# A change to a kernel

A Trainium2 kernel in Tile. Each change is traced through the code before it is run; then its result is given, and at the end why.

## The inputs

From the reference program:

~~~python
kernel_name = 'mk_hybrid_d2_jaxref_r8_948e2f'
~~~

The reference program's inputs, by name, type and shape:

~~~text
L0_attn_a_x: float32 [2, 1024, 128]
L0_attn_a_query_proj: float32 [16, 64, 128]
L0_attn_a_key_proj: float32 [128, 64]
L0_attn_a_value_proj: float32 [128, 64]
L0_attn_a_output_proj: float32 [128, 16, 64]
L0_attn_b_w_q: float32 [16, 64, 128]
L0_attn_b_w_k: float32 [16, 64, 128]
L0_attn_b_w_v: float32 [16, 64, 128]
L0_attn_b_w_o: float32 [128, 1024]
L0_ffn_weight: float32 [128, 128]
L0_ffn_bias: float32 [128]
L1_attn_a_Wq: float32 [128, 16, 64]
L1_attn_a_Wkv_down: float32 [128, 32]
L1_attn_a_Wk_up: float32 [32, 16, 64]
L1_attn_a_Wv_up: float32 [32, 16, 64]
L1_attn_a_Wout: float32 [16, 64, 128]
L1_attn_b_Q_w: float32 [16, 128, 64]
L1_attn_b_Q_b: float32 [16, 64]
L1_attn_b_K_w: float32 [16, 128, 64]
L1_attn_b_K_b: float32 [16, 64]
L1_attn_b_V_w: float32 [16, 128, 64]
L1_attn_b_V_b: float32 [16, 64]
L1_attn_b_O_w: float32 [16, 64, 128]
L1_attn_b_O_b: float32 [128]
L1_ffn_router: float32 [128, 8]
L1_ffn_experts_gate: float32 [8, 128, 64]
L1_ffn_experts_up: float32 [8, 128, 64]
L1_ffn_experts_down: float32 [8, 64, 128]
L1_ffn_shared_gate: float32 [128, 128]
L1_ffn_shared_up: float32 [128, 128]
L1_ffn_shared_down: float32 [128, 128]
~~~

## The kernel

This version passes the check below.

~~~python
from collections import deque
from contextlib import ExitStack
import concourse.bass as bass
import concourse.tile as tile
from concourse import mybir
from concourse.masks import make_identity
from concourse._compat import with_exitstack
F32 = mybir.dt.float32
BF16 = mybir.dt.bfloat16
I32 = mybir.dt.int32
AF = mybir.ActivationFunctionType
ALU = mybir.AluOpType
AX = mybir.AxisListType
PSUM = bass.MemoryType.PSUM
P = 128
B, S, D = 2, 1024, 128
NT = S // P
H, DH = 16, 64
NPAIR = H // 2
QB = 512
NQB = S // QB
TPB = QB // P
AB = 256
NAB = S // AB
TPA = AB // P
NE, DE = 8, 64
LD = 32
MXB = 32
NEG = -float(2.0**100)
SCALE = 1.0 / 8.0
@with_exitstack
def kernel_body(ctx: ExitStack, tc: tile.TileContext, a: dict, out: bass.AP):
    nc = tc.nc
    const = ctx.enter_context(tc.tile_pool(name="const", bufs=1))
    wpool = ctx.enter_context(tc.tile_pool(name="attn_w", bufs=1))
    xpool = ctx.enter_context(tc.tile_pool(name="x", bufs=1))
    lnp = ctx.enter_context(tc.tile_pool(name="ln", bufs=1))
    work = ctx.enter_context(tc.tile_pool(name="work", bufs=2))
    small = ctx.enter_context(tc.tile_pool(name="small", bufs=4))
    qkp = ctx.enter_context(tc.tile_pool(name="qk", bufs=2))
    attp = ctx.enter_context(tc.tile_pool(name="att", bufs=3))
    probp = ctx.enter_context(tc.tile_pool(name="prob", bufs=2))
    probTp = ctx.enter_context(tc.tile_pool(name="probT", bufs=1))
    ps_s = ctx.enter_context(tc.tile_pool(name="ps_s", bufs=2, space=PSUM))
    ps_av = ctx.enter_context(tc.tile_pool(name="ps_av", bufs=1, space=PSUM))
    ps_m = ctx.enter_context(tc.tile_pool(name="ps_m", bufs=3, space=PSUM))
    x_sb = []
    for b in range(B):
        xb = xpool.tile([P, NT, D], F32, tag=f"x{b}", name=f"x{b}")
        for g in range(NT // TPB):
            nc.sync.dma_start(
                out=xb[:, g * TPB : (g + 1) * TPB, :],
                in_=a["x"][b, g * QB : (g + 1) * QB, :].rearrange("(t p) d -> p t d", p=P),
            )
        x_sb.append(xb)
    def load_attn(names):
        w = {}
        for key, src in names.items():
            ap = a[src]
            if key == "wo":
                t = wpool.tile([P, NPAIR, D], F32, tag="wo", name=f"wo_{src}")
                nc.sync.dma_start(out=t, in_=ap.rearrange("(c p) d -> p c d", p=P))
            elif key == "wk2":
                t = wpool.tile([D, 2, DH], F32, tag=key, name=f"{key}_{src}")
                for h in range(2):
                    nc.sync.dma_start(out=t[:, h, :], in_=ap)
            else:
                t = wpool.tile(list(ap.shape), F32, tag=key, name=f"{key}_{src}")
                nc.sync.dma_start(out=t, in_=ap)
            w[key] = t
        return w
    w_names = [
        {"wk2": "l0a_wk", "wv1": "l0a_wv", "wq": "l0a_wq"},
        {"wq": "l0b_wq", "wk": "l0b_wk", "wv": "l0b_wv"},
        None,
        {"wq": "l1b_wq", "wk": "l1b_wk", "wv": "l1b_wv"},
    ]
    wo_names = ["l0a_wo", "l0b_wo", "l1a_wo", "l1b_wo"]
    weights = {0: load_attn(w_names[0])}
    wo = {0: load_attn({"wo": wo_names[0]})["wo"]}
    ident = const.tile([P, P], F32, tag="ident", name="ident")
    make_identity(nc, ident)
    stats = {}
    def norms(b, nm):
        mv = small.tile([P, NT, 2], F32, tag="bmv", name=f"bmv_{nm}", bufs=2)
        va = small.tile([P, NT], F32, tag="lnva", name=f"lnva_{nm}", bufs=2)
        y = small.tile([P, NT], F32, tag="lny", name=f"lny_{nm}", bufs=2)
        t2 = small.tile([P, NT], F32, tag="lnt", name=f"lnt_{nm}", bufs=2)
        stats[nm] = mv, y
        for g in range(NQB):
            st = small.tile([P, TPB, nc.vector.BN_STATS_DIM], F32, tag="bst", name=f"bst_{nm}_{g}")
            for t in range(TPB):
                nc.vector.bn_stats(out=st[:, t, :], in_=x_sb[b][:, g * TPB + t, :])
                nc.vector.bn_aggr(out=mv[:, g * TPB + t, :], in_=st[:, t, :])
                if t % 2:
                    yield
        nc.vector.tensor_scalar(out=va, in0=mv[:, :, 1], scalar1=1e-5, scalar2=None, op0=ALU.add)
        nc.vector.tensor_scalar(
            out=t2.bitcast(I32), in0=va.bitcast(I32), scalar1=1, scalar2=None,
            op0=ALU.arith_shift_right,
        )
        nc.vector.tensor_scalar(
            out=y.bitcast(I32), in0=t2.bitcast(I32), scalar1=-1.0, scalar2=float(0x5F3759DF),
            op0=ALU.mult, op1=ALU.add,
        )
        for _ in range(3):
            nc.gpsimd.tensor_tensor(out=t2, in0=y, in1=y, op=ALU.mult)
            nc.gpsimd.tensor_tensor(out=t2, in0=t2, in1=va, op=ALU.mult)
            nc.gpsimd.tensor_scalar(
                out=t2, in0=t2, scalar1=-0.5, scalar2=1.5, op0=ALU.mult, op1=ALU.add
            )
            nc.gpsimd.tensor_tensor(out=y, in0=y, in1=t2, op=ALU.mult)
            yield
    def normed(b, g, nm):
        mv, y = stats[nm]
        xn = lnp.tile([P, TPB, D], F32, tag="xn", name=f"xn_{nm}_{g}")
        for t in range(TPB):
            n = g * TPB + t
            nc.vector.tensor_scalar(
                out=xn[:, t, :], in0=x_sb[b][:, n, :], scalar1=mv[:, n, 0:1],
                scalar2=y[:, n : n + 1], op0=ALU.subtract, op1=ALU.mult,
            )
        return xn
    def add_bias(b, g, bias):
        xt = group(b, g)
        nc.gpsimd.tensor_tensor(
            out=xt, in0=xt, in1=bias.unsqueeze(1).to_broadcast([P, TPB, D]), op=ALU.add
        )
    def transpose_into(xT, xn, nm):
        pt = ps_m.tile([P, QB], F32, tag="pm", name=f"pt_{nm}")
        for t in range(TPB):
            nc.tensor.transpose(pt[:, t * P : (t + 1) * P], xn[:, t, :], ident)
        nc.scalar.copy(xT, pt)
    def group(b, g):
        return x_sb[b][:, g * TPB : (g + 1) * TPB, :]
    def mx_round(src, n, nm):
        nb = n // MXB
        blk = src.rearrange("p (c k) -> p c k", k=MXB)
        sc = small.tile([P, QB // MXB], F32, tag="mxs", name=f"mxs_{nm}")
        rs = small.tile([P, QB // MXB], F32, tag="mxr", name=f"mxr_{nm}")
        nc.vector.tensor_reduce(
            out=sc[:, :nb], in_=blk, axis=AX.X, op=ALU.max, apply_absolute_value=True
        )
        nc.vector.tensor_scalar(
            out=sc[:, :nb], in0=sc[:, :nb], scalar1=1.0 / 7.5, scalar2=1e-30,
            op0=ALU.mult, op1=ALU.max,
        )
        nc.vector.reciprocal(out=rs[:, :nb], in_=sc[:, :nb])
        yield None
        def tmp(k):
            return work.tile([P, QB], F32, tag="f512", name=f"mx{k}_{nm}", bufs=6)[:, :n]
        y, m, t, r = tmp("y"), tmp("m"), tmp("t"), tmp("r")
        nc.vector.tensor_tensor(
            out=y.rearrange("p (c k) -> p c k", k=MXB), in0=blk,
            in1=rs[:, :nb].unsqueeze(2).to_broadcast([P, nb, MXB]), op=ALU.mult,
        )
        nc.vector.tensor_scalar(
            out=m.bitcast(I32), in0=y.bitcast(I32), scalar1=0x7F800000, scalar2=None,
            op0=ALU.bitwise_and,
        )
        yield None
        nc.vector.tensor_scalar(out=m, in0=m, scalar1=1.0, scalar2=None, op0=ALU.max)
        big = 1.5 * 2.0**20
        nc.vector.scalar_tensor_tensor(out=t, in0=m, scalar=big, in1=y, op0=ALU.mult, op1=ALU.add)
        yield None
        nc.vector.scalar_tensor_tensor(out=r, in0=m, scalar=-big, in1=t, op0=ALU.mult, op1=ALU.add)
        nc.vector.tensor_tensor(out=t, in0=r, in1=y, op=ALU.subtract)
        yield None
        nc.vector.scalar_tensor_tensor(out=t, in0=t, scalar=16.0, in1=m, op0=ALU.mult, op1=ALU.is_ge)
        nc.vector.scalar_tensor_tensor(out=t, in0=t, scalar=0.125, in1=m, op0=ALU.mult, op1=ALU.mult)
        yield None
        nc.vector.tensor_tensor(out=r, in0=r, in1=t, op=ALU.subtract)
        nc.vector.tensor_tensor(
            out=y.rearrange("p (c k) -> p c k", k=MXB), in0=r.rearrange("p (c k) -> p c k", k=MXB),
            in1=sc[:, :nb].unsqueeze(2).to_broadcast([P, nb, MXB]), op=ALU.mult,
        )
        yield y
    ffn_wT = const.tile([P, D], F32, tag="ffn_wT", name="ffn_wT")
    def quantize_weight():
        for wd in mx_round(ffn_w, D, "w"):
            yield
        pw = ps_m.tile([P, QB], F32, tag="pm", name="pw")
        nc.tensor.transpose(pw[:, :D], wd, ident)
        nc.scalar.copy(ffn_wT, pw[:, :D])
        yield
    def dense_group(nm, b, g, last):
        k = f"{nm}{b}{g}"
        xt = group(b, g)
        xn = normed(b, g, f"{nm}{b}")
        add_bias(b, g, ffn_bias)
        yield
        for xd in mx_round(xn.rearrange("p t d -> p (t d)"), QB, k):
            yield
        xT = lnp.tile([P, QB], F32, tag="xTf", name=f"xT_{k}")
        transpose_into(xT, xd.rearrange("p (t d) -> p t d", d=D), k)
        yield
        po = ps_m.tile([P, TPB, D], F32, tag="pm", name=f"po_{k}")
        for t in range(TPB):
            nc.tensor.matmul(
                po[:, t, :], lhsT=xT[:, t * P : (t + 1) * P], rhs=ffn_wT, start=True, stop=True
            )
        nc.vector.tensor_tensor(out=xt, in0=xt, in1=po, op=ALU.add)
        yield
    def moe_group(nm, b, g, last):
        k = f"{nm}{b}{g}"
        xt = group(b, g)
        xT = lnp.tile([P, QB], F32, tag="xTf", name=f"xT_{k}")
        xn = normed(b, g, f"{nm}{b}")
        yield
        transpose_into(xT, xn, k)
        yield
        pr = ps_m.tile([P, TPB, NE], F32, tag="pm", name=f"pr_{k}")
        for t in range(TPB):
            nc.tensor.matmul(
                pr[:, t, :], lhsT=xT[:, t * P : (t + 1) * P], rhs=m_router, start=True, stop=True
            )
        mx = small.tile([P, TPB], F32, tag="rmx", name=f"rmx_{k}")
        nc.vector.tensor_reduce(out=mx, in_=pr, axis=AX.X, op=ALU.max)
        pb = small.tile([P, TPB, NE], F32, tag="rpb", name=f"rpb_{k}")
        nc.vector.tensor_tensor(
            out=pb, in0=pr, in1=mx.unsqueeze(2).to_broadcast([P, TPB, NE]), op=ALU.subtract
        )
        nc.scalar.activation(pb, pb, AF.Exp)
        yield
        sm = small.tile([P, TPB], F32, tag="rsm", name=f"rsm_{k}")
        nc.vector.tensor_reduce(out=sm, in_=pb, axis=AX.X, op=ALU.add)
        nc.vector.reciprocal(out=sm, in_=sm)
        nc.vector.tensor_tensor(
            out=pb, in0=pb, in1=sm.unsqueeze(2).to_broadcast([P, TPB, NE]), op=ALU.mult
        )
        yield
        pe = pb.unsqueeze(3).to_broadcast([P, TPB, NE, NE])
        pj = pb.unsqueeze(2).to_broadcast([P, TPB, NE, NE])
        gt = work.tile([P, TPB, NE, NE], F32, tag="rgt", name=f"rgt_{k}", bufs=1)
        eq = work.tile([P, TPB, NE, NE], F32, tag="req", name=f"req_{k}", bufs=1)
        nc.vector.tensor_tensor(out=gt, in0=pj, in1=pe, op=ALU.is_gt)
        nc.vector.tensor_tensor(out=eq, in0=pj, in1=pe, op=ALU.is_equal)
        nc.vector.tensor_tensor(
            out=eq, in0=eq, in1=lower.unsqueeze(1).to_broadcast([P, TPB, NE, NE]), op=ALU.mult
        )
        yield
        nc.vector.tensor_tensor(out=gt, in0=gt, in1=eq, op=ALU.add)
        rank = small.tile([P, TPB, NE], F32, tag="rrk", name=f"rrk_{k}")
        nc.vector.tensor_reduce(out=rank, in_=gt, axis=AX.X, op=ALU.add)
        coef = small.tile([P, TPB, NE], F32, tag="rcf", name=f"rcf_{k}")
        nc.vector.scalar_tensor_tensor(
            out=coef, in0=rank, scalar=1.5, in1=pb, op0=ALU.is_lt, op1=ALU.mult
        )
        yield
        pc = ps_m.tile([NE, QB], F32, tag="pm", name=f"pc_{k}")
        for t in range(TPB):
            nc.tensor.transpose(pc[:, t * P : (t + 1) * P], coef[:, t, :], ident)
        coefT = work.tile([NE, QB], F32, tag="cfT", name=f"cfT_{k}", bufs=1)
        nc.scalar.copy(coefT, pc)
        yield
        hid = []
        for c in range(NE // 2 + 1):
            wg = m_gate[:, c * P : (c + 1) * P] if c < NE // 2 else m_sgate
            wu = m_up[:, c * P : (c + 1) * P] if c < NE // 2 else m_sup
            gg = ps_m.tile([P, QB], F32, tag="pm", name=f"gg_{k}_{c}")
            nc.tensor.matmul(gg, lhsT=wg, rhs=xT, start=True, stop=True)
            sg = work.tile([P, QB], F32, tag="t512", name=f"sg_{k}_{c}")
            nc.scalar.activation(sg, gg, AF.Tanh, scale=0.5)
            nc.vector.scalar_tensor_tensor(
                out=sg, in0=sg, scalar=1.0, in1=gg, op0=ALU.add, op1=ALU.mult
            )
            yield
            uu = ps_m.tile([P, QB], F32, tag="pm", name=f"uu_{k}_{c}")
            nc.tensor.matmul(uu, lhsT=wu, rhs=xT, start=True, stop=True)
            hc = work.tile([P, QB], F32, tag="f512", name=f"hid_{k}_{c}", bufs=6)
            nc.vector.scalar_tensor_tensor(
                out=hc, in0=sg, scalar=0.5, in1=uu, op0=ALU.mult, op1=ALU.mult
            )
            hid.append(hc)
            if c < NE // 2:
                cb = ps_m.tile([P, QB], F32, tag="pm", name=f"cb_{k}_{c}")
                nc.tensor.matmul(
                    cb, lhsT=sel[:, c].rearrange("e h d -> e (h d)"), rhs=coefT,
                    start=True, stop=True,
                )
                nc.vector.tensor_tensor(out=hc, in0=hc, in1=cb, op=ALU.mult)
            yield
        po = ps_m.tile([P, TPB, D], F32, tag="pm", name=f"po_{k}")
        for t in range(TPB):
            for c in range(NE // 2 + 1):
                nc.tensor.matmul(
                    po[:, t, :], lhsT=hid[c][:, t * P : (t + 1) * P],
                    rhs=m_down[:, c, :] if c < NE // 2 else m_sdown,
                    start=(c == 0), stop=(c == NE // 2),
                )
            if t % 2:
                yield
        nc.vector.tensor_tensor(out=xt, in0=xt, in1=po, op=ALU.add)
        if last:
            nc.sync.dma_start(
                out=out[b, g * QB : (g + 1) * QB, :].rearrange("(t p) d -> p t d", p=P), in_=xt
            )
        yield
    layers = [
        dict(nm="a", causal=False, kind="shared", ffn=dense_group, fnm="f"),
        dict(nm="b", causal=True, kind="full", ffn=dense_group, fnm="g"),
        dict(nm="c", causal=True, kind="latent", ffn=moe_group, fnm="m"),
        dict(nm="d", causal=True, kind="bias", ffn=moe_group, fnm="n"),
    ]
    xTs, kvs, qT, kT, vs = {}, {}, {}, {}, {}
    ROWS = [slice(h * DH, (h + 1) * DH) for h in range(2)]
    QUARTERS = [slice(r * LD, (r + 1) * LD) for r in range(4)]
    def absorb():
        wq = const.tile([D, NPAIR, 2, 2, LD], F32, tag="c_wqk", name="c_wqk")
        for h in range(2):
            ph = ps_m.tile([P, NPAIR, 2, LD], F32, tag="pm", name=f"pwqk_{h}")
            for p in range(NPAIR):
                nc.tensor.matmul(
                    ph[:, p].rearrange("d r c -> d (r c)"), lhsT=c_wqT[ROWS[h], p, :],
                    rhs=c_wkT[ROWS[h], p].rearrange("k r c -> k (r c)"), start=True, stop=True,
                )
            nc.scalar.copy(wq[:, :, h], ph)
            yield
        weights[2] = {"wq": wq.rearrange("d p h r c -> d (p h r c)")}
        wo[2] = const.tile([P, NPAIR, D], F32, tag="c_wvo", name="c_wvo")
        n = NPAIR // 2
        for hf in range(2):
            for h in range(2):
                ph = ps_m.tile([P, n, D], F32, tag="pm", name=f"pwvo_{hf}{h}")
                for p in range(n):
                    nc.tensor.matmul(
                        ph[ROWS[h], p, :],
                        lhsT=c_wvT[ROWS[h], hf * n + p].rearrange("k r c -> k (r c)"),
                        rhs=c_wo[ROWS[h], hf * n + p, :], start=True, stop=True,
                    )
                nc.scalar.copy(wo[2][ROWS[h], hf * n : (hf + 1) * n], ph[ROWS[h]])
                yield
    def start_batch(li, b):
        L, w = layers[li], weights.get(li)
        k = f"{L['nm']}{b}"
        xT = lnp.tile([P, S], F32, tag="xT", name=f"xT_{k}", bufs=2)
        yield from norms(b, k)
        for g in range(NQB):
            xn = normed(b, g, k)
            if L["kind"] == "bias":
                add_bias(b, g, b_o)
            yield
            transpose_into(xT[:, g * QB : (g + 1) * QB], xn, f"{k}_{g}")
            yield
        xTs[li, b] = kvs[li, b] = xT
        if L["kind"] == "latent":
            lT = work.tile([P, S], F32, tag="latT", name=f"latT_{k}", bufs=2)
            for hf in range(NQB):
                pl = ps_m.tile([P, QB], F32, tag="pm", name=f"pl_{k}_{hf}")
                cols = slice(hf * QB, (hf + 1) * QB)
                nc.tensor.matmul(
                    pl, lhsT=wkvd.rearrange("d r c -> d (r c)"), rhs=xT[:, cols],
                    start=True, stop=True,
                )
                nc.scalar.copy(lT[:, cols], pl)
                yield
            lat = work.tile([P, NT, LD], F32, tag="lat", name=f"lat_{k}", bufs=2)
            pl = ps_m.tile([P, NT, LD], F32, tag="pm", name=f"pl_{k}")
            for t in range(NT):
                nc.tensor.matmul(
                    pl[:, t, :], lhsT=xT[:, t * P : (t + 1) * P], rhs=wkvd[:, 0, :],
                    start=True, stop=True,
                )
            nc.scalar.copy(lat, pl)
            yield
            for p in range(NPAIR):
                kT[li, b, p], vs[li, b, p] = lT, lat
        if L["kind"] == "shared":
            kk = qkp.tile([P, S], F32, tag="k", name=f"k_{k}")
            for hf in range(NQB):
                pk = ps_m.tile([P, QB], F32, tag="pm", name=f"pk_{k}_{hf}")
                cols = slice(hf * QB, (hf + 1) * QB)
                nc.tensor.matmul(
                    pk, lhsT=w["wk2"].rearrange("p h d -> p (h d)"), rhs=xT[:, cols],
                    start=True, stop=True,
                )
                nc.scalar.copy(kk[:, cols], pk)
                yield
            v = qkp.tile([P, NT, 2, DH], F32, tag="v", name=f"v_{k}")
            pv = ps_m.tile([P, NT, DH], F32, tag="pm", name=f"pv_{k}")
            for t in range(NT):
                nc.tensor.matmul(
                    pv[:, t, :], lhsT=xT[:, t * P : (t + 1) * P], rhs=w["wv1"],
                    start=True, stop=True,
                )
            nc.scalar.copy(v[:, :, 0, :], pv)
            nc.vector.tensor_copy(v[:, :, 1, :], pv)
            yield
            for p in range(NPAIR):
                kT[li, b, p], vs[li, b, p] = (kk, kk), v
    def exchange(o, i):
        for h in range(2):
            nc.sync.dma_start(out=o[ROWS[h], :], in_=i[ROWS[1 - h], :])
    def project(u):
        li, b, p = u
        L, w = layers[li], weights[li]
        k = f"{L['nm']}{b * NPAIR + p}"
        hd = slice(p * P, (p + 1) * P)
        latent = L["kind"] == "latent"
        q = qkp.tile([P, S], F32, tag="q", name=f"q_{k}")
        qx = None if latent else qkp.tile([P, S], F32, tag="qx", name=f"qx_{k}")
        qT[u] = q, qx
        for hf in range(NQB):
            cols = slice(hf * QB, (hf + 1) * QB)
            pp = ps_m.tile([P, QB], F32, tag="pm", name=f"pq_{k}_{hf}")
            nc.tensor.matmul(
                pp, lhsT=w["wq"][:, hd], rhs=xTs[li, b][:, cols], start=True, stop=True
            )
            if L["kind"] == "bias":
                nc.scalar.activation(
                    q[:, cols], pp, AF.Identity, bias=b_q[:, p : p + 1], scale=SCALE
                )
            else:
                nc.scalar.mul(q[:, cols], pp, SCALE)
            if hf == NQB - 1 and not latent:
                exchange(qx, q)
            yield
        if L["kind"] in ("shared", "latent"):
            return
        kk = qkp.tile([P, S], F32, tag="k", name=f"k_{k}")
        kx = qkp.tile([P, S], F32, tag="kx", name=f"kx_{k}")
        kT[u] = kk, kx
        for hf in range(NQB):
            cols = slice(hf * QB, (hf + 1) * QB)
            pp = ps_m.tile([P, QB], F32, tag="pm", name=f"pk_{k}_{hf}")
            nc.tensor.matmul(
                pp, lhsT=w["wk"][:, hd], rhs=kvs[li, b][:, cols], start=True, stop=True
            )
            if L["kind"] == "bias":
                nc.scalar.activation(kk[:, cols], pp, AF.Identity, bias=b_k[:, p : p + 1])
            else:
                nc.scalar.copy(kk[:, cols], pp)
            if hf == NQB - 1:
                exchange(kx, kk)
            yield
        v = vs[u] = qkp.tile([P, NT, 2, DH], F32, tag="v", name=f"v_{k}")
        for hf in range(NQB):
            pv = ps_m.tile([P, TPB, P], F32, tag="pm", name=f"pv_{k}_{hf}")
            for t in range(TPB):
                kt = hf * TPB + t
                nc.tensor.matmul(
                    pv[:, t, :], lhsT=kvs[li, b][:, kt * P : (kt + 1) * P], rhs=w["wv"][:, hd],
                    start=True, stop=True,
                )
            o = v[:, hf * TPB : (hf + 1) * TPB].rearrange("p t h d -> p t (h d)")
            if hf == 0:
                nc.scalar.copy(o, pv)
            else:
                nc.vector.tensor_copy(o, pv)
            yield
    def tag_of(u):
        li, b, p = u
        return f"{layers[li]['nm']}{b * NPAIR + p}"
    FULL_STEPS = [[qt] for qt in range(NT)]
    CAUSAL_STEPS = [[7], [6, 0], [5, 1], [4, 2], [3]]
    BANKS = {False: [[0, 1], [2, 3]], True: [[3], [0, 2], [1]]}
    probT, pv_of = {}, {}
    def keys(u, qt):
        return qt + 1 if layers[u[0]]["causal"] else NT
    def step_of(u, qts):
        k = f"{tag_of(u)}_{qts[0]}"
        at = {}
        if len(qts) == 2:
            at = {qts[1]: 0, qts[0]: keys(u, qts[1]) * P}
        else:
            at = {qts[0]: QB - min(QB, keys(u, qts[0]) * P // 2)}
        return dict(
            u=u, qts=qts, at=at, k=k, pr=probp.tile([P, 2, S], F32, tag="pr", name=f"pr_{k}")
        )
    def scores(st):
        u, qts, at, k = st["u"], st["qts"], st["at"], st["k"]
        causal, latent = layers[u[0]]["causal"], layers[u[0]]["kind"] == "latent"
        sc = [ps_s.tile([P, 2 * QB], F32, tag="sc", name=f"sc_{k}_{h}") for h in range(2)]
        rows = LD if latent else DH
        un, ov = (unit4, over4) if latent else (unit, over)
        def operands(h, half):
            if latent:
                return QUARTERS[2 * h + half], qT[u][0], kT[u]
            x = 1 if h != half else 0
            return ROWS[half], qT[u][x], kT[u][x]
        def product(h, half, qt, k0, k1, diagonal):
            r, q, kk = operands(h, half)
            yield nc.tensor.matmul(
                sc[h][:, at[qt] + k0 : at[qt] + k1], lhsT=q[r, qt * P : (qt + 1) * P],
                rhs=kk[r, k0:k1], start=True, stop=not diagonal,
            )
            d = at[qt] + qt * P
            for f in range(P // rows if diagonal else 0):
                yield nc.tensor.matmul(
                    sc[h][:, d + f * rows : d + P], lhsT=un[r, f, :], rhs=ov[r, f, f * rows :],
                    start=False, stop=(f == P // rows - 1),
                )
        def lower(h):
            if len(qts) == 2:
                yield from product(h, 0, qts[1], 0, keys(u, qts[1]) * P, True)
            yield from product(h, 0, qts[0], 0, QB - at[qts[0]], False)
        def upper(h):
            mid = QB - at[qts[0]]
            yield from product(h, 1, qts[0], mid, keys(u, qts[0]) * P, causal)
        def in_turn(gens):
            while gens:
                gens = [g for g in gens if next(g, None) is not None]
        if latent:
            in_turn([half(h) for h in range(2) for half in (lower, upper)])
        nmaxs = []
        for h in range(2):
            if not latent:
                in_turn([lower(h), upper(h)])
            nmax = small.tile([P, len(qts)], F32, tag="nmax", name=f"nmax_{k}_{h}")
            for n, qt in enumerate(qts):
                c = slice(at[qt], at[qt] + keys(u, qt) * P)
                nc.vector.tensor_reduce(
                    out=nmax[:, n : n + 1], in_=sc[h][:, c], axis=AX.X, op=ALU.max, negate=True
                )
            nmaxs.append(nmax)
        return sc, nmaxs
    def exponentials(st, h, sc, nmax):
        u, k = st["u"], f"{st['k']}_{h}"
        tot = small.tile([P, len(st["qts"])], F32, tag="tot", name=f"tot_{k}")
        for n, qt in enumerate(st["qts"]):
            c = slice(st["at"][qt], st["at"][qt] + keys(u, qt) * P)
            nc.scalar.activation(
                st["pr"][:, h, c], sc[:, c], AF.Exp, bias=nmax[:, n : n + 1],
                accum_out=tot[:, n : n + 1],
            )
        return st, h, tot
    def normalize(st, h, tot):
        u, pr, k = st["u"], st["pr"], f"{st['k']}_{h}"
        rec = small.tile([P, len(st["qts"])], F32, tag="rec", name=f"rec_{k}")
        nc.vector.reciprocal(out=rec, in_=tot)
        for n, qt in enumerate(st["qts"]):
            c = slice(st["at"][qt], st["at"][qt] + keys(u, qt) * P)
            nc.gpsimd.tensor_scalar(
                out=pr[:, h, c], in0=pr[:, h, c], scalar1=rec[:, n : n + 1], scalar2=1.0,
                op0=ALU.mult, op1=ALU.mult,
            )
    def transposes(st):
        u, pr = st["u"], st["pr"]
        causal = layers[u[0]]["causal"]
        parts = [
            (qt, k0, min(k0 + 2, keys(u, qt)))
            for qt in st["qts"] for k0 in range(0, keys(u, qt), 2)
        ]
        for n, (qt, k0, k1) in enumerate(parts):
            qb, cols = qt // TPA, slice(qt % TPA * P, (qt % TPA + 1) * P)
            if (u, qb) not in probT:
                nk = (qb + 1) * TPA if causal else NT
                full = nk > NT // 2 + 1
                probT[u, qb] = probTp.tile(
                    [P, 2, NT if full else nk, AB], F32, tag="prT" if full else f"prT{nk}",
                    name=f"prT_{tag_of(u)}_{qb}", bufs=2 if full else 1,
                )
            pt = ps_m.tile([P, 2, 2, P], F32, tag="pm", name=f"pp_{tag_of(u)}_{qt}_{k0}")
            for h in range(2):
                for kt in range(k0, k1):
                    c0 = st["at"][qt] + kt * P
                    nc.tensor.transpose(pt[:, h, kt - k0, :], pr[:, h, c0 : c0 + P], ident)
            o, i = probT[u, qb][:, :, k0:k1, cols], pt[:, :, : k1 - k0, :]
            if n % 2:
                nc.scalar.copy(o, i)
            else:
                nc.vector.tensor_copy(o, i)
            yield
    def weigh(u, qb, bank, kt, ends):
        li, b, p = u
        causal = layers[li]["causal"]
        nkt = keys(u, (qb + 1) * TPA - 1)
        n, nb = bank.index(qb), len(bank)
        if kt == 0 and n == 0:
            pv_of[u] = ps_av.tile([P, 2, AB], F32, tag="av", name=f"av_{tag_of(u)}_{qb}")
        av = pv_of[u]
        c0 = max(0, kt - qb * TPA) * P if causal else 0
        pT = probT[u, qb]
        for h in range(2):
            if layers[li]["kind"] == "latent":
                o = av[QUARTERS[2 * h + kt % 2], n]
                if kt == 1 and c0:
                    nc.tensor.matmul(
                        o[:, :c0], lhsT=zeros, rhs=pT[:, h, 0, :c0], start=True, stop=True
                    )
                nc.tensor.matmul(
                    o[:, c0:], lhsT=vs[u][:, kt, :], rhs=pT[:, h, kt, c0:], start=(kt < 2),
                    stop=(kt >= nkt - 2),
                )
            else:
                nc.tensor.matmul(
                    av[ROWS[h], n, c0:], lhsT=vs[u][:, kt, h, :], rhs=pT[:, h, kt, c0:],
                    start=(kt == 0), stop=(kt == nkt - 1),
                )
        if ends:
            o = attp.tile([P, 2, AB], F32, tag="at", name=f"attnT_{tag_of(u)}_{qb}")
            if layers[li]["kind"] == "bias":
                nc.scalar.activation(
                    o[:, :nb], av[:, :nb], AF.Identity, bias=b_v[:, p : p + 1]
                )
            else:
                nc.scalar.copy(o[:, :nb], av[:, :nb])
            outs.append((u, bank, o))
    def out_product(u, bank, attnT):
        li, b, p = u
        nb = len(bank)
        po = ps_m.tile([P, 2, TPA, D], F32, tag="pm", name=f"po_{tag_of(u)}_{bank[0]}")
        for n in range(nb):
            for t in range(TPA):
                nc.tensor.matmul(
                    po[:, n, t, :], lhsT=attnT[:, n, t * P : (t + 1) * P], rhs=wo[li][:, p, :],
                    start=True, stop=True,
                )
        xt = x_sb[b].rearrange("p (n t) d -> p n t d", t=TPA)
        xt = xt[:, bank[0] : bank[-1] + 1 : max(1, bank[-1] - bank[0])]
        nc.vector.tensor_tensor(out=xt, in0=xt, in1=po[:, :nb], op=ALU.add)
        done[li, b] = done.get((li, b), 0) + 1
        if done[li, b] == NPAIR * len(BANKS[layers[li]["causal"]]):
            side.append(between(li, b))
    def between(li, b):
        L = layers[li]
        if b == B - 1 and li in (0, 2):
            wo[li + 1] = load_attn({"wo": wo_names[li + 1]})["wo"]
        yield from norms(b, f"{L['fnm']}{b}")
        for g in range(NQB):
            yield from L["ffn"](L["fnm"], b, g, li == 3)
        if li < 3:
            yield from start_batch(li + 1, b)
    units = [(li, b, p) for li in range(4) for b in range(B) for p in range(NPAIR)]
    steps = []
    for n, u in enumerate(units):
        qtss = CAUSAL_STEPS if layers[u[0]]["causal"] else FULL_STEPS
        steps += [(n, u, qts, i, len(qtss)) for i, qts in enumerate(qtss)]
    def drain(gen):
        for _ in gen:
            pass
    def some(queue, n):
        while n >= 1 and queue:
            try:
                next(queue[0])
                n -= 1
            except StopIteration:
                queue.popleft()
        return n
    side, products, outs, waiting, complete, done = deque(), deque(), deque(), deque(), {}, {}
    def products_of(u, qb):
        causal = layers[u[0]]["causal"]
        bank = next(x for x in BANKS[causal] if qb in x)
        nkt = keys(u, (qb + 1) * TPA - 1)
        return [(u, qb, bank, kt, qb == bank[-1] and kt == nkt - 1) for kt in range(nkt)]
    def weigh_some(n):
        while n and products:
            part = products.popleft()
            weigh(*part)
            n -= 1
            if part[-1]:
                return
    ctx.enter_context(tc.manual_schedule())
    drain(start_batch(0, 0))
    drain(project(units[0]))
    def mask_of(n, nm):
        res = []
        for what, op, fill in (("unit", ALU.not_equal, 1.0), ("over", ALU.is_ge, NEG)):
            t = work.tile([P, P // n, P], F32, tag="f512", name=f"{what}{nm}_f", bufs=6)
            nc.gpsimd.memset(t, 0.0)
            for r in range(0, P, n):
                for f in range(P // n):
                    nc.gpsimd.affine_select(
                        out=t[r : r + n, f, :], in_=t[r : r + n, f, :], pattern=[[-1, P]],
                        compare_op=op, fill=fill, base=f * n, channel_multiplier=1,
                    )
            o = const.tile([P, P // n, P], BF16, tag=f"{what}{nm}", name=f"{what}{nm}")
            nc.vector.tensor_copy(o, t)
            res.append(o)
        return res
    unit, over = mask_of(DH, "")
    unit4, over4 = mask_of(LD, "4")
    zeros = const.tile([P, LD], F32, tag="zeros", name="zeros")
    nc.gpsimd.memset(zeros, 0.0)
    sel = const.tile([NE, NE // 2, 2, DE], F32, tag="sel", name="sel")
    nc.gpsimd.memset(sel, 1.0)
    nc.gpsimd.affine_select(
        out=sel, in_=sel, pattern=[[-2, NE // 2], [-1, 2], [0, DE]], compare_op=ALU.is_equal,
        fill=0.0, base=0, channel_multiplier=1,
    )
    lower = const.tile([P, NE, NE], F32, tag="lower", name="lower")
    nc.gpsimd.memset(lower, 1.0)
    nc.gpsimd.affine_select(
        out=lower, in_=lower, pattern=[[1, NE], [-1, NE]], compare_op=ALU.is_gt,
        fill=0.0, base=0, channel_multiplier=0,
    )
    def load_const(name, shape, src, eng=nc.sync):
        t = const.tile(shape, F32, tag=name, name=name)
        eng.dma_start(out=t, in_=src)
        return t
    ffn_w = load_const("ffn_w", [P, D], a["ffn_w"])
    ffn_bias = load_const("ffn_bias", [P, D], a["ffn_b"].partition_broadcast(P))
    wkvd = const.tile([D, 4, LD], F32, tag="wkvd", name="wkvd")
    for r in range(4):
        nc.sync.dma_start(out=wkvd[:, r, :], in_=a["l1a_wkvd"])
    c_wqT = wpool.tile([P, NPAIR, D], F32, tag="wk", name="c_wqT")
    c_wo = wpool.tile([P, NPAIR, D], F32, tag="wv", name="c_wo")
    for t, src in ((c_wqT, "l1a_wqT"), (c_wo, "l1a_wo")):
        nc.sync.dma_start(out=t, in_=a[src].rearrange("(c p) d -> p c d", p=P))
    c_wkT = const.tile([P, NPAIR, 2, LD], F32, tag="c_wkT", name="c_wkT")
    c_wvT = const.tile([P, NPAIR, 2, LD], F32, tag="c_wvT", name="c_wvT")
    for r in range(2):
        for t, src in ((c_wkT, "l1a_wkT"), (c_wvT, "l1a_wvT")):
            nc.sync.dma_start(out=t[:, :, r, :], in_=a[src].rearrange("(c p) d -> p c d", p=P))
    b_q = load_const("b_q", [P, NPAIR], a["l1b_bq"])
    nc.gpsimd.tensor_scalar(
        out=b_q, in0=b_q, scalar1=SCALE, scalar2=1.0, op0=ALU.mult, op1=ALU.mult
    )
    b_k = load_const("b_k", [P, NPAIR], a["l1b_bk"])
    b_v = load_const("b_v", [P, NPAIR], a["l1b_bv"])
    b_o = load_const("b_o", [P, D], a["l1b_bo"].partition_broadcast(P))
    m_router = load_const("m_router", [D, NE], a["m_router"])
    m_gate = load_const("m_gate", [D, NE * DE], a["m_gate"])
    m_up = load_const("m_up", [D, NE * DE], a["m_up"])
    m_down = load_const("m_down", [P, NE // 2, D], a["m_down"].rearrange("(c p) d -> p c d", p=P))
    m_sgate = load_const("m_sgate", [D, P], a["m_sgate"])
    m_sup = load_const("m_sup", [D, P], a["m_sup"])
    m_sdown = load_const("m_sdown", [P, D], a["m_sdown"])
    side += [quantize_weight(), start_batch(0, 1), absorb()]
    SIDE = [1.1, 1.5, 1.8, 1.8]
    coming, last, share = deque(), -1, 0.0
    for n, u, qts, i, total in [*steps, *[(None, None, None, 0, 1)] * 2]:
        new = None
        if n is not None:
            if n != last:
                last = n
                some(coming, 9)
                if n + 1 < len(units):
                    nu = units[n + 1]
                    if nu[:2] != u[:2]:
                        if nu[0] not in weights:
                            weights[nu[0]] = load_attn(w_names[nu[0]])
                        while nu[:2] not in xTs:
                            some(side, 1)
                    coming.append(project(nu))
                    if layers[nu[0]]["kind"] == "shared":
                        when = [0, 0, 1, 0, 1, 0, 0, 0]
                    elif layers[nu[0]]["kind"] == "latent":
                        when = [1, 0, 1, 0, 0]
                    elif total == NT:
                        when = [0, 1, 1, 0, 1, 1, 1, 1]
                    else:
                        when = [2, 1, 1, 1, 1]
            new = step_of(u, qts)
            sc, nmaxs = scores(new)
            heads = [exponentials(new, h, sc[h], nmaxs[h]) for h in range(2)]
        ready = len(outs)
        weigh_some(4)
        st = waiting.popleft() if waiting else None
        tr = transposes(st) if st else ()
        for part, _ in enumerate(tr):
            if part == 1 and new:
                normalize(*heads[0])
        if new:
            if not st:
                normalize(*heads[0])
            normalize(*heads[1])
            waiting.append(new)
            if coming:
                some(coming, when[i])
        if st:
            for qt in st["qts"]:
                key = st["u"], qt // TPA
                complete[key] = complete.get(key, 0) + 1
                if complete[key] == TPA:
                    products += products_of(*key)
        for _ in range(ready):
            out_product(*outs.popleft())
        share = some(side, min(share + (1.8 if n is None else SIDE[u[0]]), 3.0))
    while products or outs or side:
        weigh_some(4)
        if outs:
            out_product(*outs.popleft())
        some(side, 1)
def _layouts(i):
    dm = D
    return {
        "x": i["L0_attn_a_x"],
        "l0a_wq": i["L0_attn_a_query_proj"].transpose(2, 0, 1).reshape(dm, H * DH),
        "l0a_wk": i["L0_attn_a_key_proj"],
        "l0a_wv": i["L0_attn_a_value_proj"],
        "l0a_wo": i["L0_attn_a_output_proj"].transpose(1, 2, 0).reshape(H * DH, dm),
        "l0b_wq": i["L0_attn_b_w_q"].transpose(2, 0, 1).reshape(dm, H * DH),
        "l0b_wk": i["L0_attn_b_w_k"].transpose(2, 0, 1).reshape(dm, H * DH),
        "l0b_wv": i["L0_attn_b_w_v"].transpose(2, 0, 1).reshape(dm, H * DH),
        "l0b_wo": i["L0_attn_b_w_o"].transpose(1, 0),
        "ffn_w": i["L0_ffn_weight"],
        "ffn_b": i["L0_ffn_bias"],
        "l1a_wqT": i["L1_attn_a_Wq"].reshape(dm, H * DH).transpose(1, 0),
        "l1a_wkvd": i["L1_attn_a_Wkv_down"],
        "l1a_wkT": i["L1_attn_a_Wk_up"].reshape(LD, H * DH).transpose(1, 0),
        "l1a_wvT": i["L1_attn_a_Wv_up"].reshape(LD, H * DH).transpose(1, 0),
        "l1a_wo": i["L1_attn_a_Wout"].reshape(H * DH, dm),
        "l1b_wq": i["L1_attn_b_Q_w"].transpose(1, 0, 2).reshape(dm, H * DH),
        "l1b_wk": i["L1_attn_b_K_w"].transpose(1, 0, 2).reshape(dm, H * DH),
        "l1b_wv": i["L1_attn_b_V_w"].transpose(1, 0, 2).reshape(dm, H * DH),
        "l1b_wo": i["L1_attn_b_O_w"].reshape(H * DH, dm),
        "l1b_bq": i["L1_attn_b_Q_b"].reshape(NPAIR, P).transpose(1, 0),
        "l1b_bk": i["L1_attn_b_K_b"].reshape(NPAIR, P).transpose(1, 0),
        "l1b_bv": i["L1_attn_b_V_b"].reshape(NPAIR, P).transpose(1, 0),
        "l1b_bo": i["L1_attn_b_O_b"],
        "m_router": i["L1_ffn_router"],
        "m_gate": i["L1_ffn_experts_gate"].transpose(1, 0, 2).reshape(dm, NE * DE),
        "m_up": i["L1_ffn_experts_up"].transpose(1, 0, 2).reshape(dm, NE * DE),
        "m_down": i["L1_ffn_experts_down"].reshape(NE * DE, dm),
        "m_sgate": i["L1_ffn_shared_gate"],
        "m_sup": i["L1_ffn_shared_up"],
        "m_sdown": i["L1_ffn_shared_down"],
    }
def kernel(**inputs):
    import numpy as _np
    import concourse.bacc as _bacc
    import concourse.tile as _tile
    from concourse import mybir as _mybir
    from concourse.bass_utils import run_bass_kernel_spmd as _run
    nc = _bacc.Bacc("TRN2", target_bir_lowering=False, num_devices=1)
    arrays, aps = {}, {}
    for name, v in _layouts({n: _np.asarray(v) for n, v in inputs.items()}).items():
        v = _np.ascontiguousarray(v)
        arrays[f"in_{name}"] = v
        aps[name] = nc.dram_tensor(
            f"in_{name}", v.shape, _mybir.dt.from_np(v.dtype), kind="ExternalInput"
        ).ap()
    out = nc.dram_tensor("out_0", (B, S, D), _mybir.dt.float32, kind="ExternalOutput").ap()
    with _tile.TileContext(nc) as tc:
        kernel_body(tc, aps, out)
    r = _run(nc, [arrays], core_ids=[0])
    return r.results[0]["out_0"]
~~~

## The check

Each version is built for the chip and then run in the instruction-level simulator with its race detector on. The run must end, and the outputs must be finite and agree with the reference within bounds. A version can fail by a data race, a semaphore race, a deadlock, NaN or inf, wrong values, a read of memory that it has not written, or a refusal by the build. The simulator fills memory that was never written with NaN and refuses most reads of bytes that still belong to an earlier tile. Tile gives a tile its slot at its first write; tiles of one tag take their slots in the order in which the code first writes them, while other ready work may be reordered; a deadlock over slots is found when the kernel is built.

## Change 1, to the kernel above

~~~diff
--- before.py
+++ after.py
@@ -81,7 +81,7 @@
     ident = const.tile([P, P], F32, tag="ident", name="ident")
     make_identity(nc, ident)
     stats = {}
-    def norms(b, nm):
+    def norms(b, nm, eng=nc.gpsimd):
         mv = small.tile([P, NT, 2], F32, tag="bmv", name=f"bmv_{nm}", bufs=2)
         va = small.tile([P, NT], F32, tag="lnva", name=f"lnva_{nm}", bufs=2)
         y = small.tile([P, NT], F32, tag="lny", name=f"lny_{nm}", bufs=2)
@@ -104,16 +104,17 @@
             op0=ALU.mult, op1=ALU.add,
         )
         for _ in range(3):
-            nc.gpsimd.tensor_tensor(out=t2, in0=y, in1=y, op=ALU.mult)
-            nc.gpsimd.tensor_tensor(out=t2, in0=t2, in1=va, op=ALU.mult)
-            nc.gpsimd.tensor_scalar(
+            eng.tensor_tensor(out=t2, in0=y, in1=y, op=ALU.mult)
+            eng.tensor_tensor(out=t2, in0=t2, in1=va, op=ALU.mult)
+            eng.tensor_scalar(
                 out=t2, in0=t2, scalar1=-0.5, scalar2=1.5, op0=ALU.mult, op1=ALU.add
             )
-            nc.gpsimd.tensor_tensor(out=y, in0=y, in1=t2, op=ALU.mult)
-            yield
-    def normed(b, g, nm):
+            eng.tensor_tensor(out=y, in0=y, in1=t2, op=ALU.mult)
+            yield
+    def normed(b, g, nm, xn=None):
         mv, y = stats[nm]
-        xn = lnp.tile([P, TPB, D], F32, tag="xn", name=f"xn_{nm}_{g}")
+        if xn is None:
+            xn = lnp.tile([P, TPB, D], F32, tag="xn", name=f"xn_{nm}_{g}")
         for t in range(TPB):
             n = g * TPB + t
             nc.vector.tensor_scalar(
@@ -201,11 +202,20 @@
             )
         nc.vector.tensor_tensor(out=xt, in0=xt, in1=po, op=ALU.add)
         yield
-    def moe_group(nm, b, g, last):
+    def moe_group(nm, b, g, last, eng=nc.gpsimd, other=False):
         k = f"{nm}{b}{g}"
         xt = group(b, g)
-        xT = lnp.tile([P, QB], F32, tag="xTf", name=f"xT_{k}")
-        xn = normed(b, g, f"{nm}{b}")
+        if other:
+            mem = qkp.tile([P, S], F32, tag="qx", name=f"xT_{k}")
+            xT, xn = mem[:, :QB], mem[:, QB:].rearrange("p (t d) -> p t d", d=D)
+            hids = [
+                probp.tile([P, 2, S], F32, tag="pr", name=f"hid_{k}_{n}").rearrange(
+                    "p h (c q) -> p (h c) q", q=QB
+                ) for n in range(2)
+            ]
+        else:
+            xT, xn = lnp.tile([P, QB], F32, tag="xTf", name=f"xT_{k}"), None
+        xn = normed(b, g, f"{nm}{b}", xn)
         yield
         transpose_into(xT, xn, k)
         yield
@@ -231,8 +241,14 @@
         yield
         pe = pb.unsqueeze(3).to_broadcast([P, TPB, NE, NE])
         pj = pb.unsqueeze(2).to_broadcast([P, TPB, NE, NE])
-        gt = work.tile([P, TPB, NE, NE], F32, tag="rgt", name=f"rgt_{k}", bufs=1)
-        eq = work.tile([P, TPB, NE, NE], F32, tag="req", name=f"req_{k}", bufs=1)
+        if other:
+            gt, eq = (
+                hids[1][:, c, : TPB * NE * NE].rearrange("p (t e j) -> p t e j", e=NE, j=NE)
+                for c in (2, 3)
+            )
+        else:
+            gt = work.tile([P, TPB, NE, NE], F32, tag="rgt", name=f"rgt_{k}", bufs=1)
+            eq = work.tile([P, TPB, NE, NE], F32, tag="req", name=f"req_{k}", bufs=1)
         nc.vector.tensor_tensor(out=gt, in0=pj, in1=pe, op=ALU.is_gt)
         nc.vector.tensor_tensor(out=eq, in0=pj, in1=pe, op=ALU.is_equal)
         nc.vector.tensor_tensor(
@@ -247,10 +263,20 @@
             out=coef, in0=rank, scalar=1.5, in1=pb, op0=ALU.is_lt, op1=ALU.mult
         )
         yield
-        pc = ps_m.tile([NE, QB], F32, tag="pm", name=f"pc_{k}")
+        c3 = small.tile([P, TPB, 3, NE], BF16, tag="rc3", name=f"rc3_{k}", bufs=2)
+        for n in range(3):
+            eng.tensor_scalar(
+                out=c3[:, :, n, :], in0=coef, scalar1=1.0, scalar2=None, op0=ALU.mult
+            )
+            if n < 2:
+                eng.tensor_tensor(out=coef, in0=coef, in1=c3[:, :, n, :], op=ALU.subtract)
+        yield
+        pc = ps_m.tile([3 * NE, QB], BF16, tag="pm", name=f"pc_{k}")
         for t in range(TPB):
-            nc.tensor.transpose(pc[:, t * P : (t + 1) * P], coef[:, t, :], ident)
-        coefT = work.tile([NE, QB], F32, tag="cfT", name=f"cfT_{k}", bufs=1)
+            nc.tensor.transpose(
+                pc[:, t * P : (t + 1) * P], c3[:, t].rearrange("p n e -> p (n e)"), ident_b
+            )
+        coefT = work.tile([3 * NE, QB], BF16, tag="cfT", name=f"cfT_{k}", bufs=2)
         nc.scalar.copy(coefT, pc)
         yield
         hid = []
@@ -267,7 +293,10 @@
             yield
             uu = ps_m.tile([P, QB], F32, tag="pm", name=f"uu_{k}_{c}")
             nc.tensor.matmul(uu, lhsT=wu, rhs=xT, start=True, stop=True)
-            hc = work.tile([P, QB], F32, tag="f512", name=f"hid_{k}_{c}", bufs=6)
+            if other:
+                hc = hids[c // 4][:, c % 4, :]
+            else:
+                hc = work.tile([P, QB], F32, tag="f512", name=f"hid_{k}_{c}", bufs=6)
             nc.vector.scalar_tensor_tensor(
                 out=hc, in0=sg, scalar=0.5, in1=uu, op0=ALU.mult, op1=ALU.mult
             )
@@ -537,6 +566,7 @@
     def transposes(st):
         u, pr = st["u"], st["pr"]
         causal = layers[u[0]]["causal"]
+        by_act = (2, 4) if layers[u[0]]["kind"] == "latent" else (1, 3)
         parts = [
             (qt, k0, min(k0 + 2, keys(u, qt)))
             for qt in st["qts"] for k0 in range(0, keys(u, qt), 2)
@@ -556,7 +586,7 @@
                     c0 = st["at"][qt] + kt * P
                     nc.tensor.transpose(pt[:, h, kt - k0, :], pr[:, h, c0 : c0 + P], ident)
             o, i = probT[u, qb][:, :, k0:k1, cols], pt[:, :, : k1 - k0, :]
-            if n % 2:
+            if n in by_act:
                 nc.scalar.copy(o, i)
             else:
                 nc.vector.tensor_copy(o, i)
@@ -616,6 +646,15 @@
         L = layers[li]
         if b == B - 1 and li in (0, 2):
             wo[li + 1] = load_attn({"wo": wo_names[li + 1]})["wo"]
+        if li == 3 and b == B - 1:
+            yield from norms(b, f"{L['fnm']}{b}", nc.vector)
+            gens = [
+                L["ffn"](L["fnm"], b, g, True, eng=nc.vector, other=g == 1) for g in range(NQB)
+            ]
+            while gens:
+                gens = [g for g in gens if next(g, 1) is None]
+                yield
+            return
         yield from norms(b, f"{L['fnm']}{b}")
         for g in range(NQB):
             yield from L["ffn"](L["fnm"], b, g, li == 3)
@@ -670,14 +709,17 @@
         return res
     unit, over = mask_of(DH, "")
     unit4, over4 = mask_of(LD, "4")
+    ident_b = const.tile([P, P], BF16, tag="ident_b", name="ident_b")
+    nc.vector.tensor_copy(ident_b, ident)
     zeros = const.tile([P, LD], F32, tag="zeros", name="zeros")
     nc.gpsimd.memset(zeros, 0.0)
-    sel = const.tile([NE, NE // 2, 2, DE], F32, tag="sel", name="sel")
-    nc.gpsimd.memset(sel, 1.0)
-    nc.gpsimd.affine_select(
-        out=sel, in_=sel, pattern=[[-2, NE // 2], [-1, 2], [0, DE]], compare_op=ALU.is_equal,
-        fill=0.0, base=0, channel_multiplier=1,
-    )
+    sel = const.tile([3 * NE, NE // 2, 2, DE], BF16, tag="sel", name="sel")
+    nc.gpsimd.memset(sel, 0.0)
+    for n in range(3):
+        nc.gpsimd.affine_select(
+            out=sel, in_=sel, pattern=[[-2, NE // 2], [-1, 2], [0, DE]],
+            compare_op=ALU.not_equal, fill=1.0, base=-n * NE, channel_multiplier=1,
+        )
     lower = const.tile([P, NE, NE], F32, tag="lower", name="lower")
     nc.gpsimd.memset(lower, 1.0)
     nc.gpsimd.affine_select(
@@ -746,6 +788,14 @@
             heads = [exponentials(new, h, sc[h], nmaxs[h]) for h in range(2)]
         ready = len(outs)
         weigh_some(4)
+        def others():
+            if new and coming:
+                some(coming, when[i])
+            for _ in range(ready):
+                out_product(*outs.popleft())
+        early = new and layers[u[0]]["kind"] == "latent"
+        if early:
+            others()
         st = waiting.popleft() if waiting else None
         tr = transposes(st) if st else ()
         for part, _ in enumerate(tr):
@@ -756,16 +806,14 @@
                 normalize(*heads[0])
             normalize(*heads[1])
             waiting.append(new)
-            if coming:
-                some(coming, when[i])
+        if not early:
+            others()
         if st:
             for qt in st["qts"]:
                 key = st["u"], qt // TPA
                 complete[key] = complete.get(key, 0) + 1
                 if complete[key] == TPA:
                     products += products_of(*key)
-        for _ in range(ready):
-            out_product(*outs.popleft())
         share = some(side, min(share + (1.8 if n is None else SIDE[u[0]]), 3.0))
     while products or outs or side:
         weigh_some(4)
~~~

### Trace

1. Diff in order.
- `norms` takes `eng`; the Newton steps on `t2`, `y`, `va` use it.
- `normed` takes an optional destination `xn`.
- `moe_group` takes `eng` and `other`; with `other`, `xT` and `xn` share a `qx` tile, and the hidden tiles plus `gt`/`eq` live in two `pr` tiles.
- `coef` is split into three BF16 parts `c3` (tag `rc3`), transposed through `ident_b` into a BF16 `pc`; `coefT` becomes [24, 512] BF16 with two slots.
- `transposes` picks the Scalar copies by `by_act`.
- `between(3, 1)` interleaves two `moe_group` generators.
- `ident_b` is added; `sel` becomes [24, 4, 2, 64] BF16, built by three selects.
- The main loop moves `some(coming, ...)` and `out_product` into `others()`, called before the transposes in latent steps.

2. `norms`/`normed`. `eng=nc.gpsimd` is evaluated after `nc = tc.nc`. On Vector all operands are SBUF F32. Each step reads `y` and `t2` just written on the same engine. The Trainium skill's Vector page warns that the drain does not make such a read safe without a semaphore; these are tile operands, whose semaphores Tile generates. `normed` allocates `xn` only when given None, so its readers always see what its loop wrote.

3. The BF16 split. Is each operand legal? `c3` is [128, 4, 3, 8]; `c3[:, :, n, :]` is [128, 4, 8] with step 24, matching `coef`. Everything is SBUF, so GpSimd may touch it. Trip n=0 writes the rounded coefficient and subtracts it from `coef`; n=1 rounds the remainder and subtracts; n=2 rounds what is left. All 96 elements per partition are written before the transposes read them. Three 8-bit significands cover about 24 bits, so F32 coefficients survive. A GpSimd `tensor_scalar` with `scalar2=None` is new; other GpSimd calls carry a second multiply by 1.0. The same argument form appears on Vector, as in `scalar2=None, op0=ALU.max`. Nothing printed bars it on GpSimd; some uncertainty stays here.

4. The transpose. `c3[:, t]` flattens to [128, 24], identity [128, 128] BF16, output [24, 128] BF16. The PSUM page says a transpose writes the input dtype uncast, two 2-byte slots per word, each at its own address where runs are even and start on 4 bytes. Offsets are t·256 bytes, counts 128: right. `pc` is 1,024 bytes, inside a 2 KiB bank. Scalar reads BF16 from PSUM, a read of any dtype being allowed, and writes SBUF.

5. The selector. Memset 0 everywhere, then `not_equal` fills 1 where p - 8n - 2c - h = 0. For n=0, p=5: c=2, h=1. For n=2, p=16: c=0, h=0; p=23: c=3, h=1. For n=1, p=4 the value is -4 - 2c - h, never zero, so no stray one appears. Column p = n·8+e matches the flattening `n e`. The product `cb` is K=24, both operands BF16, F32 accumulation of three parts times one: it rebuilds the coefficient. `ident_b` and `sel` are assigned before the main loop, and MoE first runs after layer 2's attention.

6. `other` storage. `mem` is [128, 1024]: `xT` columns 0–511, `xn` 512–1023 viewed as [4, 128]. `normed` fills all of `xn` before the transpose. `hids[n]` is [128, 2, 1024] viewed as [128, 4, 512]; strides 1024 and 512 merge evenly. Hidden c=0..3 go to `hids[0]`, c=4 to `hids[1][:, 0]`. `gt` and `eq` take slices 2 and 3 of `hids[1]`, 256 of 512 elements each, and do not meet slice 0.

7. Can those slots be free? `pr` has two, `qx` two. `between(3, 1)` joins `side` when `done[3, 1]` reaches 8·3 = 24, thus after the last `out_product`, which needs all products, which need all `transposes`. Every reader of `pr` is already issued. The final `qx` readers are score matmuls issued earlier still. `hids[1]` is first written by `gt` before `hids[0]` by the hidden product, but both slots are vacant, so either order obtains a slot.

8. Does interleaving the two groups starve a tag?
- `xTf` and `xn` have one slot each, used only by g=0.
- `t512` has two: g0 holds `sg` over one yield, g1 holds its own; g0's next `sg` comes after its old one was read. Peak two.
- `pm` has three: `pr`, `pc`, `gg`, `uu`, `cb` are consumed before their yield; only `po` crosses yields, one per group. Peak two.
- `f512`: five of six for g0. `cfT` and `rc3`: two live, two slots.
- `small` tags: two live in four slots, `bmv`/`lny` once.

The filter `next(g, 1) is None` keeps a generator that yields None and drops an exhausted one, so both run to their output DMA. The two groups add to disjoint halves of `x_sb[1]`.

9. `by_act`. The longest parts lists are [6, 0]: 4+1 = 5, [5, 1]: 3+1 = 4, [4, 2]: 3+2 = 5; the full case has 4. Index 4 goes to Scalar for latent and Vector otherwise; every part is copied by one branch.

10. `others()`. At a non-latent step it runs after `waiting.append(new)`: projection first, then out products. Previously `products +=` sat between; neither reads `products`. At a latent step it runs after `weigh_some(4)`; `ready` was taken before that, so `outs` holds at least `ready` entries. With `new` None, `early` is None, the guard skips `coming`, and out products still run. Could an early projection wait on a later instruction? Its `q` slot belonged to unit n-1, whose last scores were issued in an earlier step. For c to d, `qx`, `k`, `kx`, `v` last belonged to layers before c, whose readers are long issued. `pm` tiles are read at once. No cycle forms. `when` is assigned whenever `coming` is filled.

11. Space: `sel` drops from 2,048 to 1,024 bytes; `cfT` stays at 2·1,024; `ident_b` adds 256 and `rc3` 2·192. The sum falls.

12. Weighing. No step produced a fault. The riskiest new access is the reuse of `pr` slots for hidden tiles, closed by `done[li, b] == NPAIR * len(BANKS[...])`, which places it after every reader of the old tiles. The remaining doubt is builder acceptance of the GpSimd BF16 forms in step 3. The forecast is a pass.

Verdict before the run: it passes the check (chance of passing: 84 in 100).

### Result

The version passed the check. It also gave the right result on a Trainium2 chip.

## Why change 1 passed

A near version deadlocked:

~~~text
DeadlockException: Deadlock detected!
Tile rgt_n11_27712 (needed by I-27714, InstTensorTensor from kernel.py::244) is waiting for a slot of tag 'rgt' of pool 'work' (bufs=1); all of that tag's slots are held by rgt_n10_27707.
If the tiles on a line above must be live at the same time, raise bufs= for their tag or give some of them another tag.
  line 865, in kernel: with _tile.TileContext(nc) as tc:
~~~

From that version to this one:

~~~diff
--- before.py
+++ after.py
@@ -112,7 +112,8 @@
             eng.tensor_tensor(out=y, in0=y, in1=t2, op=ALU.mult)
             yield
-    def normed(b, g, nm):
+    def normed(b, g, nm, xn=None):
         mv, y = stats[nm]
-        xn = lnp.tile([P, TPB, D], F32, tag="xn", name=f"xn_{nm}_{g}")
+        if xn is None:
+            xn = lnp.tile([P, TPB, D], F32, tag="xn", name=f"xn_{nm}_{g}")
         for t in range(TPB):
             n = g * TPB + t
@@ -206,5 +207,6 @@
         xt = group(b, g)
         if other:
-            xT = qkp.tile([P, S], F32, tag="qx", name=f"xT_{k}")[:, :QB]
+            mem = qkp.tile([P, S], F32, tag="qx", name=f"xT_{k}")
+            xT, xn = mem[:, :QB], mem[:, QB:].rearrange("p (t d) -> p t d", d=D)
             hids = [
                 probp.tile([P, 2, S], F32, tag="pr", name=f"hid_{k}_{n}").rearrange(
@@ -213,6 +215,6 @@
             ]
         else:
-            xT = lnp.tile([P, QB], F32, tag="xTf", name=f"xT_{k}")
-        xn = normed(b, g, f"{nm}{b}")
+            xT, xn = lnp.tile([P, QB], F32, tag="xTf", name=f"xT_{k}"), None
+        xn = normed(b, g, f"{nm}{b}", xn)
         yield
         transpose_into(xT, xn, k)
@@ -240,6 +242,12 @@
         pe = pb.unsqueeze(3).to_broadcast([P, TPB, NE, NE])
         pj = pb.unsqueeze(2).to_broadcast([P, TPB, NE, NE])
-        gt = work.tile([P, TPB, NE, NE], F32, tag="rgt", name=f"rgt_{k}", bufs=1)
-        eq = work.tile([P, TPB, NE, NE], F32, tag="req", name=f"req_{k}", bufs=1)
+        if other:
+            gt, eq = (
+                hids[1][:, c, : TPB * NE * NE].rearrange("p (t e j) -> p t e j", e=NE, j=NE)
+                for c in (2, 3)
+            )
+        else:
+            gt = work.tile([P, TPB, NE, NE], F32, tag="rgt", name=f"rgt_{k}", bufs=1)
+            eq = work.tile([P, TPB, NE, NE], F32, tag="req", name=f"req_{k}", bufs=1)
         nc.vector.tensor_tensor(out=gt, in0=pj, in1=pe, op=ALU.is_gt)
         nc.vector.tensor_tensor(out=eq, in0=pj, in1=pe, op=ALU.is_equal)
~~~

The easiest break is slot starvation once `gens = [g for g in gens if next(g, 1) is None]` alternates the two last MoE groups. The near version let both groups take `tag="rgt"` and `tag="req"` with `bufs=1`. Group 0 writes `gt` and yields; its later `out=gt, in0=gt, in1=eq` and the reduction of `gt` are issued after group 1's first write. Under `tc.manual_schedule()` those are all Vector instructions, so the releasing reads likely sit behind the write that waits for them. The message says this: `rgt_n11_27712` waits while `rgt_n10_27707` holds the only slot.

In the passing version `if other:` puts `gt` and `eq` in slices 2 and 3 of `hids[1]`, so group 1 never asks for `rgt` or `req`. The `pr` slots are free by then, because `between` starts only after all out products of the batch. The hidden product of chunk 4 uses slice 0, so nothing overlaps.

The same diff moves `xn` as well, but the message does not name it; its readers are Tensor transposes, which do not queue behind Vector, so it is likely not a cause. A version with only that move was not run.

The deciding rule, that a one-slot tag cannot serve two tiles live together, comes from the message.

The trace in hindsight. Steps 6 to 8 decided it: `gt`/`eq` in `hids[1]`, vacant `pr` slots, then the question of starvation. Step 8 lists the shared tags but never names `rgt` or `req`, the very tags of the near deadlock; only step 6 covers them.

Step 3 is false in "other GpSimd calls carry a second multiply by 1.0": `norms` calls GpSimd `tensor_scalar` with `scalar2=1.5` and `op1=ALU.add`.

The pass settles step 3's open doubt: the build takes the `scalar2=None` BF16 form on GpSimd, and the chip result was right. No step rests on left-out lines.

To carry over. When two generators are interleaved, list every one-slot tag whose tile crosses a yield and check whether its releasing reader is queued on the same engine behind the second generator's first write.
